# Hybrid linear-attention and causal softmax-attention blocks with butterfly-weight feed-forward layers

A Trainium2 kernel in raw Bass, and a series of changes to it. Each change is traced through the code, then its result is given.

Before the main loop, SP and Pool load weights by DMA (semaphores `wload` and `pre`), and PE, ACT and DVE turn butterfly stage weights into dense feed-forward weights. Every engine then runs its own `Fori(0, B)` loop of 8 trips, one batch element per trip. PE writes matmul results, those of `pv` in `obank` aside, into six PSUM `ring` banks in the fixed order of `psum_order`. A bank counts as full through its `full` semaphore, and from a trip's seventh take on PE retakes it only after the wait that `copied` gives for the key six takes earlier. Ordering between engines is by explicit semaphores: `after(s, k)` gives the target `it * s.per + k`, and DVE, ACT and Pool evacuate, normalise, mask and gate between PE's steps.

## The inputs

The reference program's inputs, by name, type and shape:

~~~text
L0_attn_a_hidden_states: float32 [8, 512, 256]
L0_attn_a_xp_mu: float32 [256]
L0_attn_a_xp_W1: float32 [160, 256]
L0_attn_a_xp_W2: float32 [256, 160]
L0_attn_a_x_bias: float32 [5, 256]
L0_attn_a_r_W: float32 [512, 256]
L0_attn_a_w_A: float32 [64, 256]
L0_attn_a_w_B: float32 [512, 64]
L0_attn_a_w_b: float32 [512]
L0_attn_a_k_W: float32 [512, 256]
L0_attn_a_v_W: float32 [256, 256]
L0_attn_a_g_A: float32 [64, 256]
L0_attn_a_g_B: float32 [256, 64]
L0_attn_a_g_b: float32 [256]
L0_attn_a_bonus: float32 [4, 128]
L0_attn_a_gn_w: float32 [256]
L0_attn_a_gn_b: float32 [256]
L0_attn_a_o_W: float32 [256, 256]
L0_attn_b_ln1_g: float32 [256]
L0_attn_b_ln1_b: float32 [256]
L0_attn_b_Wqkv: float32 [256, 768]
L0_attn_b_bqkv: float32 [768]
L0_attn_b_Wo: float32 [256, 256]
L0_attn_b_bo: float32 [256]
L0_attn_b_ln2_g: float32 [256]
L0_attn_b_ln2_b: float32 [256]
L0_attn_b_W1: float32 [256, 1024]
L0_attn_b_b1: float32 [1024]
L0_attn_b_W2: float32 [1024, 256]
L0_attn_b_b2: float32 [256]
L0_ffn_W_exp: float32 [256, 1024]
L0_ffn_b_exp: float32 [1024]
L0_ffn_up_weights: float32 [10, 512, 2, 2]
L0_ffn_up_bias: float32 [1024]
L0_ffn_down_weights: float32 [10, 512, 2, 2]
L0_ffn_W_con: float32 [1024, 256]
L0_ffn_b_con: float32 [256]
L0_ffn_down_bias: float32 [256]
~~~

## The kernel

This version passes the check below. Parts that the changes do not touch are left out, as marked.

~~~python
from contextlib import ExitStack
import numpy as np
import concourse.bass as bass
from concourse import mybir
F32 = mybir.dt.float32
F32R = mybir.dt.float32r
BF16 = mybir.dt.bfloat16
U16 = mybir.dt.uint16
ALU = mybir.AluOpType
ACT = mybir.ActivationFunctionType
AX_X = mybir.AxisListType.X
P = 128
B, T, D = 8, 512, 256
NT = T // P
NC = D // P
H, DK, DV = 4, 128, 64
LR = 64
NMIX, RMIX = 5, 32
NH, HD = 16, 16
HG = 4
NG = NH // HG
FF = 1024
NF = FF // P
EPS = 1e-5
STAGES = 10
LOW = 7
LEVELS = [0, 1, 2, 4, 8, 16, 32, 64]
MIX_ORDER = [1, 2, 0, 3, 4]
RING = 6
NEG = -1e30
COLS = {}
# ... lines 32 to 37 left out
NCOLS = _at
def psum_order():
    o = [("zt", "A", c) for c in range(NC)] + [("xl", 0), ("xl", 1)]
    def project(n):
        if n == 1:
            return [("wa",)] + [("w", h) for h in range(H)]
        if n == 2:
            return [("k", h) for h in range(H)]
        if n == 0:
            return [("r", h) for h in range(H)]
        if n == 3:
            return [("v", t) for t in range(2)]
        return [("ga",)] + [("g", c) for c in range(NC)]
# ... lines 51 to 58 left out
    def ffn(tag):
        return ([("zt", tag, c) for c in range(NC)] + [("up", tag, m) for m in range(NF)]
                + [("dn", tag, t) for t in range(2)])
# ... lines 62 to 80 left out
def hybrid_kernel(nc, io, out):
# ... lines 82 to 87 left out
    with ExitStack() as ctx:
        def sb(name, shape, dt=F32):
            return ctx.enter_context(nc.sbuf_tensor(name, shape, dt))
        class Sem:
            def __init__(self, name, per):
                self.h = ctx.enter_context(nc.semaphore(name))
                self.name, self.per, self.made = name, per, 0
        sems = []
        def sem(name, per=0):
            s = Sem(name, per)
            sems.append(s)
            return s
        def one(s):
            s.made += 1
            return s.h, 1
# ... lines 103 to 122 left out
        upb = sb("up_bias", [P, NF])
        bias_f = sb("bias_ffn", [P, D])
        bias_o = sb("bias_attn_out", [P, D])
        bias_m = sb("bias_mlp", [P, D])
        bias_v = sb("bias_v", [P, D])
        ident = sb("ident", [P, P])
        masks = sb("masks", [P, 3 + len(LEVELS), P], BF16)
        identb = masks[:, 0, :]
        future = masks[:, 1, :]
        future_t = masks[:, 2, :]
        lmask = masks[:, 3:, :]
        fold = sb("fold", [P, P])
        rope = sb("rope", [P, T])
        x = sb("x", [P, NT, D])
        z = sb("z", [P, NT, D])
        xb = sb("x_plus_bias", [P, NT, D])
        x2 = sb("x_block", [P, NT, D])
        zt = sb("z_t", [P, NC, T + 1])
        delta = sb("delta", [P, NC, T])
        mix = sb("mix", [P, 3, NC, T])
# ... lines 143 to 165 left out
        NPT = 3
# ... lines 167 to 179 left out
        ring = [ctx.enter_context(nc.psum_tensor(f"ring{i}", [P, T], F32)) for i in range(RING)]
        obank = [ctx.enter_context(nc.psum_tensor(f"attn_out{i}", [P, T], F32)) for i in range(2)]
# ... lines 182 to 208 left out
        qf_level = sem("q_level", 7 * H)
        v_ready = sem("v_ready", 2)
        gt_ready = sem("gate_tanh", NC)
        gate_ready = sem("gate_ready", NC)
        a_copied = sem("scores_copied", len(LEVELS) * H)
        gating = sem("dve_gate", 0)
        pool_gate = sem("pool_gate", 0)
        sp_gate = sem("sp_gate", 0)
        kt_ready = sem("k_rows_ready", H)
        state_ready = sem("state_ready", NT - 1)
        gstat = sem("gn_steps", 2 * NT)
        on_ready = sem("o_normed", NT)
        oaff_ready = sem("o_affine", NC)
        og_ready = sem("o_gated", NC)
# ... lines 223 to 233 left out
        rden_ready = sem("rden_ready", NG)
        attn_ready = sem("attn_ready", NG)
        at_ready = sem("attn_t_ready", NC)
        def copied(key):
# ... lines 238 to 281 left out
        pre = sem("biases_ready")
        seeded = sem("seeded")
        flat = big[:, :, :].rearrange("p a t -> p (a t)")
        UW = D + 1
        y_up = flat[:, 0:NF * UW].rearrange("p (t n) -> p t n", t=NF)
        y_up2 = flat[:, NF * UW:2 * NF * UW].rearrange("p (t n) -> p t n", t=NF)
        dflat = mix[:, :, :, :].rearrange("p a c t -> p (a c t)")
        y_dn = flat[:, 2 * NF * UW:2 * NF * UW + NF * D].rearrange("p (t n) -> p t n", t=NF)
        masks_in = flat[:, 2 * NF * UW + NF * D:2 * NF * UW + NF * D + (3 + len(LEVELS)) * P]
        bw = dflat[:, 0:3 * 2 * NF * STAGES].rearrange("p (k w t s) -> p k w t s", k=3, w=2, t=NF)
        perm = dflat[:, 512:512 + LOW * P].rearrange("p (s n) -> p s n", s=LOW)
        bcol = dflat[:, 1408:1408 + 6 * STAGES].rearrange("p (k w s) -> p k w s", k=3, w=2)
        diag = dflat[:, 1536:1536 + 4 * P].rearrange("p (r n) -> p r n", r=4)
        bmat = dflat[:, 2048:2048 + 4 * P].rearrange("p (r n) -> p r n", r=4)
        ystep = v[:, :, :].rearrange("p a b -> p (a b)")[:, 0:4 * D].rearrange("p (r n) -> p r n", r=4)
        y_st = [sb("y_step_up", [P, 2, UW]), ystep[:, 0:2, :]]
        tmp_h = sb("tmp_high", [P, UW])
        bdn = scores[:, :, :, :].rearrange("p h c n -> p (h c n)")[:, 0:NF * D].rearrange("p (t n) -> p t n", t=NF)
        def col(name, i=0):
            return cols[:, COLS[name] + i:COLS[name] + i + 1]
        block = ctx.enter_context(nc.Block())
        dflt = io
        small_loads = [
            (cols[:, :], dflt["cols"]), (ident[:, :], dflt["ident"]), (perm, dflt["perm"]),
            (masks_in, dflt["masks"].rearrange("p s n -> p (s n)")), (bw, dflt["bw"]), (y_dn, dflt["w_con"].rearrange("(t p) n -> p t n", p=P)),
        ]
        def chunked(a):
            return a.rearrange("(c p) n -> p c n", p=P)
        loads = [
            (w1[:, :, :], chunked(dflt["w1"])), (w2a[:, :], dflt["w2"][0:P, :]),
            (w2b[:, :], dflt["w2"][P:P + RMIX, :]), (wr[:, :, :], chunked(dflt["wr"])),
            (wk[:, :, :], chunked(dflt["wk"])), (wv[:, :, :], chunked(dflt["wv"])),
            (wwa[:, :, :], chunked(dflt["wwa"])), (wwb[:, :], dflt["wwb"]),
            (wga[:, :, :], chunked(dflt["wga"])), (wgb[:, :], dflt["wgb"]),
            (wo[:, :, :], chunked(dflt["wo"])), (wq_b[:, :, :], chunked(dflt["wq_b"])),
            (wk_b[:, :, :], chunked(dflt["wk_b"])), (wv_b[:, :, :], chunked(dflt["wv_b"])),
            (wo_b[:, :, :], chunked(dflt["wo_b"])), (wm1[:, :, :], chunked(dflt["wm1"])),
            (wm2[:, :, :], chunked(dflt["wm2"])), (fold[:, :], dflt["fold"]), (rope[:, :], dflt["rope"]),
        ]
        for tile, name in ((bias_f, "b_con"), (xb[:, 0, :], "down_b"), (bias_o, "bo"), (bias_m, "b2"),
                           (bias_v, "bv")):
            dst = tile[:, :] if name != "down_b" else tile
            loads.append((dst, dflt[name].rearrange("(a n) -> a n", a=1).to_broadcast([P, D])))
        N_SMALL, N_LOADS = len(small_loads), len(loads)
        w_up_dram = dflt["w_exp_t"].rearrange("(t p) n -> t p n", p=P)
        x_dram = dflt["x"].rearrange("b (t p) d -> b p t d", p=P)
        out_dram = out.rearrange("b (t p) d -> b p t d", p=P)
        @block.sync
        def _(sp):
            for dst, src in small_loads:
                sp.dma_start(dst, src).then_inc(wload.h, 16)
            with sp.Fori(0, NF) as t:
                sp.wait_ge(bl_ev[0].h, t * LOW + 1)
                sp.dma_start(y_st[0][:, 0, :], w_up_dram[t]).then_inc(bl_in.h, 16)
            with sp.Fori(0, B) as it:
                sp.dma_start(x[:, :, :], x_dram[it]).then_inc(x_in.h, 16)
                sp.wait_ge(x_ready.h, it * x_ready.per + 8)
                sp.dma_start(out_dram[it], x[:, :, :]).then_inc(x_out.h, 16)
                sp.wait_ge(x_out.h, it * 16 + 16)
                sp.sem_inc(sp_gate.h, 1)
        @block.gpsimd
        def _(pool):
            for n, (dst, src) in enumerate(loads):
                pool.dma_start(dst, src).then_inc(pre.h, 16)
            nc.gpsimd.memset(zt[:, :, :], 0.0).then_inc(*one(consts))
            nc.gpsimd.memset(scores[:, :, :, :], 0.0).then_inc(*one(consts))
# ... lines 348 to 351 left out
            nc.gpsimd.memset(power[:, 1, :], -0.5).then_inc(*one(consts))
            pool.wait_ge(pre.h, 16 * N_LOADS)
            nc.gpsimd.tensor_tensor(bias_f[:, :], bias_f[:, :], xb[:, 0, :], ALU.add).then_inc(*one(consts))
            pool.wait_ge(consts.h, 8)
            pool.wait_ge(bt_ev.h, NC * NF)
            with pool.Fori(0, B) as it:
                def after(s, k):
                    return s.h, it * s.per + k
                def bank_full(key):
                    return after(full[bank_of[key]], use_of[key] + 1)
                def rsqrt(ready, var, dst):
                    pool.wait_ge(*ready)
                    nc.gpsimd.tensor_tensor(rstd[:, dst, :], var, power[:, 0, :], ALU.add).then_inc(*one(rs_step))
                    pool.wait_ge(*after(rs_step, rs_step.made))
                    nc.gpsimd.tensor_tensor(rstd[:, dst, :], rstd[:, dst, :], power[:, 1, :], ALU.pow) \
                        .then_inc(*one(rs_ready))
                rsqrt(after(lns, 2 * NT), mv[:, :, 1], 0)
                for c in range(NC):
                    pool.wait_ge(*after(zt_ready, c + 1))
                    nc.gpsimd.tensor_tensor(delta[:, c, :], zt[:, c, 0:T], zt[:, c, 1:T + 1],
                                            ALU.subtract).then_inc(*one(delta_ready))
                for a, n in enumerate(MIX_ORDER):
                    for c in range(NC):
                        pool.wait_ge(*after(mixd_ready, a * NC + c + 1))
                        nc.gpsimd.tensor_tensor(mix[:, a % 3, c, :], mix[:, a % 3, c, :], zt[:, c, 1:T + 1],
                                                ALU.add).then_inc(*one(mix_ready))
                    if n == 1:
                        for lv in range(1, 8):
                            if lv == 1:
                                pool.wait_ge(*after(dec_ready, H))
                            else:
                                pool.wait_ge(*after(tree_ready, lv - 1))
                            pairs = dblk[lv - 1].rearrange("p h (m two) -> p h m two", two=2)
                            nc.gpsimd.tensor_tensor(dblk[lv], pairs[:, :, :, 0], pairs[:, :, :, 1],
                                                    ALU.mult).then_inc(*one(tree_ready))
                for h in range(H):
                    pool.wait_ge(*after(qf_ready, h + 1))
                    pool.sem_inc(pool_gate.h, 1)
                    nc.gpsimd.tensor_scalar(qu[:, h, :], qf[:, h, :], col("bonus", h), None,
                                            ALU.mult).then_inc(*one(qu_ready))
                pool.wait_ge(*after(tree_ready, 7))
                for lv in range(1, 8):
                    s = LEVELS[lv]
                    for h in range(H):
                        pool.wait_ge(*bank_full(("A", lv, h)))
                        if lv > 1:
                            pool.wait_ge(*after(kg_level, (lv - 2) * H + h + 1))
                        kv = kg[:, h, :].rearrange("p (m two s) -> p m two s", two=2, s=s)[:, :, 0, :]
                        dv = dblk[lv - 1][:, h, :].rearrange("p (m two) -> p m two", two=2)[:, :, 1]
                        nc.gpsimd.tensor_tensor(kv, kv, dv.unsqueeze(2).to_broadcast([P, T // (2 * s), s]),
                                                ALU.mult).then_inc(*one(kg_level))
                rsqrt(after(gstat, 2 * NT), mv[:, :, 1], 0)
                for c in range(NC):
                    pool.wait_ge(*after(oaff_ready, c + 1))
                    pool.wait_ge(*after(gate_ready, c + 1))
                    nc.gpsimd.tensor_tensor(ogate[:, c, :], ogate[:, c, :], gate[:, c, :],
                                            ALU.mult).then_inc(*one(og_ready))
                def plus(out_, a_, bias):
                    return nc.gpsimd.tensor_tensor(out_, a_, bias[:, :].unsqueeze(1).to_broadcast([P, NT, D]),
                                                   ALU.add)
                pool.wait_ge(*after(x_ready, 2))
                rsqrt(after(lns, 4 * NT), mv[:, :, 1], 0)
                plus(xb[:, :, :], x[:, :, :], bias_f).then_inc(*one(xb_ready))
                rsqrt(after(lns, 6 * NT), mv[:, :, 1], 0)
                rsqrt(after(lnb, 2), rstd[:, 1, :], 2)
                pool.wait_ge(*after(z_ready, 3 * NT))
                pool.wait_ge(*after(x_ready, 4))
                plus(xb[:, :, :], z[:, :, :], bias_o).then_inc(*one(xb_ready))
                for t in range(NG):
                    for i, src in enumerate((qp, kp)):
                        pool.wait_ge(*after(qp_ready, 2 * t + i + 1))
                        if t >= 2:
                            pool.wait_ge(*bank_full(("S", t - 2, HG - 1, 2)))
                        pool.sem_inc(pool_gate.h, 1)
                        nc.gpsimd.tensor_copy(rqk[:, t % 2, i, :], src[:, t, :]).then_inc(*one(rqk_ready))
                pool.wait_ge(*after(x2_ready, 2))
                rsqrt(after(lns, 8 * NT), mv[:, :, 1], 0)
                nc.gpsimd.tensor_tensor(xb[:, :, :], x[:, :, :], x2[:, :, :], ALU.add).then_inc(*one(xs_step))
                pool.wait_ge(*after(xs_step, 1))
                plus(xb[:, :, :], xb[:, :, :], bias_m).then_inc(*one(xb_ready))
                pool.wait_ge(*after(x_ready, 6))
                rsqrt(after(lns, 10 * NT), mv[:, :, 1], 0)
                plus(xb[:, :, :], x[:, :, :], bias_f).then_inc(*one(xb_ready))
        @block.scalar
        def _(act):
            with act.Fori(0, NF) as t:
                act.wait_ge(bl_cols.h, t + 1)
                for s in range(LOW):
# ... lines 440 to 447 left out
                    if s < LOW - 1:
                        nc.scalar.activation(y_st[0][:, (s + 1) % 2, :], ring[s % 2][:, 0:UW],
                                             ACT.Copy).then_inc(bl_ev[0].h, 1)
                    else:
# ... lines 452 to 460 left out
            with act.Fori(0, B) as it:
                def after(s, k):
                    return s.h, it * s.per + k
                def bank_full(key):
                    return after(full[bank_of[key]], use_of[key] + 1)
                def bank(key):
                    return ring[bank_of[key]]
                def turned(tag, scale=None, bias=None):
                    for c in range(NC):
                        act.wait_ge(*bank_full(("zt", tag, c)))
                        if scale is None:
                            ins = nc.scalar.activation(zt[:, c, 1:T + 1], bank(("zt", tag, c))[:, :], ACT.Copy)
                        else:
                            ins = nc.scalar.activation(zt[:, c, 1:T + 1], bank(("zt", tag, c))[:, :],
                                                       ACT.Identity, scale=col(scale, c), bias=col(bias, c))
                        ins.then_inc(*one(zt_ready))
                def evac(key, dst, done, func=ACT.Copy, rows=P, **kw):
                    act.wait_ge(*bank_full(key))
                    nc.scalar.activation(dst, bank(key)[0:rows, :], func, **kw).then_inc(*one(done))
# ... lines 480 to 506 left out
                def gelus(tag, bias):
                    for m in range(NF):
                        evac(("up", tag, m), gelu[:, m, :], gelu_ready, ACT.Gelu, bias=bias(m))
# ... lines 510 to 522 left out
                for t in range(NG):
                    for g in range(HG):
                        n = t * HG + g
                        if n >= NPT:
                            act.wait_ge(*after(pt_used, n - NPT + 1))
                        for i, (lo, hi) in enumerate(((0, 512), (512, 1024), (1024, 1280))):
                            key = ("ST", t, g, i)
                            act.wait_ge(*bank_full(key))
                            nc.scalar.activation(pt[:, n % NPT, lo:hi], bank(key)[:, 0:hi - lo], ACT.Exp,
                                                 scale=HD ** -0.5).then_inc(*one(pt_ready))
                for c in range(NC):
# ... lines 534 to 537 left out
                gelus("G", lambda m: upb[:, m:m + 1])
        @block.vector
        def _(dve):
            for i in range(3):
                dve.sem_inc(bl_mat.h, 1)
            dve.wait_ge(wload.h, 16 * N_SMALL)
            nc.vector.tensor_copy(masks[:, :, :].rearrange("p s n -> p (s n)"), masks_in).then_inc(*one(seeded))
            high = [0]
            def high_stage(src, dst, width, which, kind, s):
                m = 1 << (s - LOW)
                for t in range(NF):
                    if high[0] >= 1:
                        dve.wait_ge(bh_s.h, high[0])
                    high[0] += 1
                    nc.vector.tensor_scalar(tmp_h[:, 0:width], src[:, t, 0:width], bw[:, 0, which, t, s:s + 1], None,
                                            ALU.mult).then_inc(bh_t.h, 1)
                    dve.wait_ge(bh_t.h, high[0])
                    nc.vector.scalar_tensor_tensor(out=dst[:, t, 0:width], in0=src[:, t ^ m, 0:width],
                                                   scalar=bw[:, kind, which, t, s:s + 1], in1=tmp_h[:, 0:width],
                                                   op0=ALU.mult, op1=ALU.add).then_inc(bh_s.h, 1)
            dn_tmp = y_up
            dn_cur = y_dn
            for s in range(STAGES - 1, LOW - 1, -1):
                nxt = {STAGES - 1: dn_tmp, STAGES - 2: y_dn, LOW: bdn}[s]
                if s == LOW:
                    dve.wait_ge(consts.h, 2)
# ... lines 564 to 566 left out
            HDN = high[0]
            dve.sem_inc(bl_ev[0].h, 1)
            with dve.Fori(0, NF) as t:
                nc.vector.tensor_copy(bcol.rearrange("p k w s -> p (k w) s"),
# ... lines 571 to 573 left out
                for s in range(LOW):
# ... lines 575 to 589 left out
                    else:
                        nc.vector.tensor_copy(wdn[:, bass.ds(t, 1), :],
                                              ring[2 + s % 2][:, 0:D].unsqueeze(1)).then_inc(bl_ev[1].h, 1)
            dve.wait_ge(bl_ev[0].h, NF * LOW + 1)
            high_stage(y_up, y_up2, UW, 0, 1, LOW)
            high_stage(y_up2, y_up, UW, 0, 1, LOW + 1)
            high_stage(y_up, y_up2, UW, 0, 1, LOW + 2)
            dve.wait_ge(bh_s.h, high[0])
            for m in range(NF):
                ins = nc.vector.tensor_tensor(upb[:, m:m + 1], y_up2[:, m, D:UW], col("up_b", m), ALU.add)
            ins.then_inc(*one(seeded))
            dve.wait_ge(bt_ev.h, NC * NF)
            dve.wait_ge(consts.h, 8)
            dve.wait_ge(pre.h, 16 * N_LOADS)
            with dve.Fori(0, B) as it:
                def after(s, k):
                    return s.h, it * s.per + k
                def bank_full(key):
                    return after(full[bank_of[key]], use_of[key] + 1)
                def bank(key):
                    return ring[bank_of[key]]
                nln = [0]
                def layer_norm(src, ready, block=False):
                    base = nln[0] * 2 * NT
                    for t in range(NT):
                        dve.wait_ge(*ready(t))
                        nc.vector.bn_stats(stats[:, t, :], src[:, t, :]).then_inc(*one(lns))
                    dve.wait_ge(*after(lns, base + NT))
                    dve.sem_inc(gating.h, 1)
                    for t in range(NT):
                        nc.vector.bn_aggr(mv[:, t, :], stats[:, t, :]).then_inc(*one(lns))
                    dve.wait_ge(*after(rs_ready, (1, 3, 4, 6, 7)[nln[0]]))
                    for t in range(NT):
                        nc.vector.tensor_scalar(z[:, t, :], src[:, t, :], mv[:, t, 0:1], rstd[:, 0, t:t + 1],
                                                ALU.subtract, ALU.mult).then_inc(*one(z_ready))
                    if block:
                        nc.vector.tensor_tensor(rstd[:, 1, :], rstd[:, 0, :], rstd[:, 0, :],
# ... lines 627 to 631 left out
                def add_back(keys, res, dst, done):
                    for t, key in enumerate(keys):
                        dve.wait_ge(*bank_full(key))
                        nc.vector.tensor_tensor(dst[:, 2 * t:2 * t + 2, :].rearrange("p a b -> p (a b)"),
                                                bank(key)[:, :],
                                                res[:, 2 * t:2 * t + 2, :].rearrange("p a b -> p (a b)"),
                                                ALU.add).then_inc(*one(done))
# ... lines 639 to 661 left out
                for lv, s in enumerate(LEVELS):
                    for h in range(H):
                        key = ("A", lv, h)
                        dve.wait_ge(*bank_full(key))
                        if lv >= 1:
                            dve.wait_ge(*after(a_copied, (lv - 1) * H + h + 1))
                        dve.sem_inc(gating.h, 1)
                        nc.vector.copy_predicated(scores[:, h, :, :],
                                                  lmask[:, lv, :].bitcast(U16).unsqueeze(1).to_broadcast([P, NT, P]),
                                                  bank(key)[:, :].rearrange("p (c n) -> p c n", c=NT)) \
                            .then_inc(*one(a_copied))
                        if lv >= 1:
                            if lv > 1:
                                dve.wait_ge(*after(qf_level, (lv - 2) * H + h + 1))
                            qv = qf[:, h, :].rearrange("p (m two s) -> p m two s", two=2, s=s)[:, :, 1, :]
                            dv = dblk[lv - 1][:, h, :].rearrange("p (m two) -> p m two", two=2)[:, :, 0]
                            nc.vector.tensor_tensor(qv, qv, dv.unsqueeze(2).to_broadcast([P, T // (2 * s), s]),
                                                    ALU.mult).then_inc(*one(qf_level))
                for c in range(NT - 1):
# ... lines 681 to 690 left out
                                in1=bank(key)[:, h * DV:(h + 1) * DV], op0=ALU.mult, op1=ALU.add)
                        ins.then_inc(*one(state_ready))
                for t in range(NT):
                    dve.wait_ge(*bank_full(("o", t // 2)))
                    nc.vector.bn_stats(stats[:, t, :], bank(("o", t // 2))[:, (t % 2) * D:(t % 2 + 1) * D]) \
                        .then_inc(*one(gstat))
                dve.wait_ge(*after(gstat, NT))
                dve.sem_inc(gating.h, 1)
                for t in range(NT):
                    nc.vector.bn_aggr(mv[:, t, :], stats[:, t, :]).then_inc(*one(gstat))
                dve.wait_ge(*after(rs_ready, 2))
                for t in range(NT):
                    nc.vector.tensor_scalar(on[:, t, :], bank(("o", t // 2))[:, (t % 2) * D:(t % 2 + 1) * D],
                                            mv[:, t, 0:1], rstd[:, 0, t:t + 1], ALU.subtract,
                                            ALU.mult).then_inc(*one(on_ready))
                for t in range(2):
# ... lines 707 to 713 left out
                add_back([("dn", "F", t) for t in range(2)], xb, x, x_ready)
                layer_norm(x, lambda t: after(x_ready, 2 + t // 2 + 1), block=True)
                for t in range(NG):
                    for i, (name, b) in enumerate((("q", "bq"), ("kk", "bk"))):
# ... lines 718 to 734 left out
                def row_max(t, g):
                    c = 32 * g + HD
                    n = (t * HG + g) * 4
                    if t >= 2 and g == 0:
                        dve.wait_ge(*bank_full(("mt", t - 2)))
                    for i, (qt, lo, hi) in enumerate(((3, 0, 512), (2, 0, 384), (0, 384, 512), (1, 0, 256))):
                        b = (0, 1, 1, 2)[i]
                        key = ("S", t, g, b)
                        dve.wait_ge(*bank_full(key))
                        nc.vector.tensor_reduce(maxes[:, t % 2, qt, c:c + 1], bank(key)[:, lo:hi], AX_X,
                                                ALU.max).then_inc(*one(maxs))
                def normalised(t):
                    dve.wait_ge(*after(pt_used, HG * (t + 1)))
                    ob = obank[t % 2][:, 0:NT * HG * (HD + 1)].rearrange("p (q g e) -> p q g e", q=NT, g=HG)
                    if t >= 1:
                        dve.wait_ge(*after(attn_ready, t))
                    nc.vector.reciprocal(rden[:, :, :], ob[:, :, :, HD]).then_inc(*one(rden_ready))
                    dve.wait_ge(*after(rden_ready, t + 1))
                    nc.vector.tensor_tensor(
                        attn[:, :, 64 * t:64 * t + 64].rearrange("p q (g d) -> p q g d", g=HG), ob[:, :, :, 0:HD],
                        rden[:, :, :].unsqueeze(3).to_broadcast([P, NT, HG, HD]), ALU.mult) \
                        .then_inc(*one(attn_ready))
                for g in range(HG):
                    row_max(0, g)
# ... lines 759 to 777 left out
        def _(pe):
            mm = nc.tensor.matmul
            with pe.Fori(0, NF) as t:
                for s in range(LOW):
# ... lines 782 to 784 left out
                    pe.wait_ge(bl_ev[0].h, t * LOW + s + 1)
                    mm(ring[s % 2][:, 0:UW], bmat[:, (2 * s) % 4, :], y_st[0][:, s % 2, :], start=True,
                       stop=True).then_inc(bl_mm[0].h, 1)
                    pe.wait_ge(bl_mat.h, t * 2 * LOW + 2 * s + 3 + 2)
                    if s:
                        pe.wait_ge(bl_ev[1].h, t * LOW + s)
                        src = y_st[1][:, s % 2, :]
                    else:
                        src = bdn[:, bass.ds(t, 1), :].rearrange("p a n -> p (a n)")
                    mm(ring[2 + s % 2][:, 0:D], bmat[:, (2 * s + 1) % 4, :], src, start=True,
                       stop=True).then_inc(bl_mm[1].h, 1)
            pe.wait_ge(bh_s.h, 2 * 3 * NF)
            for m in range(NF):
                for c in range(NC):
                    n = m * NC + c
                    if n >= 4:
                        pe.wait_ge(bt_ev.h, n - 3)
                    nc.tensor.transpose(ring[n % 4][:, 0:P], y_up2[:, m, c * P:(c + 1) * P],
                                        ident[:, :]).then_inc(*one(bt_mm))
            pe.wait_ge(seeded.h, 2)
            pe.wait_ge(pre.h, 16 * N_LOADS)
            pe.wait_ge(consts.h, 8)
            with pe.Fori(0, B) as it:
                def after(s, k):
                    return s.h, it * s.per + k
                count = [0]
                def take(key):
                    assert order[count[0]] == key, (order[count[0]], key)
                    count[0] += 1
                    if count[0] > RING:
                        pe.wait_ge(*after(*copied(order[count[0] - 1 - RING])))
                    return ring[bank_of[key]]
                def filled(key):
                    return one(full[bank_of[key]])
                nln = [0]
                def turn(tag, src, ready):
                    for c in range(NC):
                        ps = take(("zt", tag, c))
                        for t in range(NT):
                            if c == 0:
                                pe.wait_ge(*ready(t))
                            ins = nc.tensor.transpose(ps[:, t * P:(t + 1) * P], src[:, t, c * P:(c + 1) * P],
                                                      ident[:, :])
                        ins.then_inc(*filled(("zt", tag, c)))
                def dense(key, w, lo, hi, src, rows=P):
                    ps = take(key)
                    for c in range(NC):
                        ins = mm(ps[0:hi - lo, :], w[:, c, lo:hi], src[:, c, :], start=(c == 0), stop=(c == NC - 1))
                    ins.then_inc(*filled(key))
                def dense_rows(keys, src, w, nk):
                    for t2, key in enumerate(keys):
                        ps = take(key)
                        for t in range(2):
                            tok = (2 * t2 + t) * P
                            for c in range(nk):
                                ins = mm(ps[:, t * D:(t + 1) * D], src[:, c, tok:tok + P], w[:, c, :],
                                         start=(c == 0), stop=(c == nk - 1))
                        ins.then_inc(*filled(key))
# ... lines 843 to 847 left out
                def low_rank(a, n):
                    pe.wait_ge(*after(xl_ready, 1 if n < 4 else 2))
                    for c in range(NC):
                        ps = take(("x5", n, c))
                        if n < 4:
                            ins = mm(ps[:, :], w2a[32 * n:32 * n + 32, c * P:(c + 1) * P], xl0[32 * n:32 * n + 32, :],
                                     start=True, stop=True)
                        else:
                            ins = mm(ps[:, :], w2b[:, c * P:(c + 1) * P], xl1[:, :], start=True, stop=True)
                        ins.then_inc(*filled(("x5", n, c)))
# ... lines 858 to 908 left out
                for c in range(NT - 1):
# ... lines 910 to 915 left out
                    ins.then_inc(*filled(("s", c)))
                pe.wait_ge(*after(a_copied, len(LEVELS) * H))
                pe.wait_ge(*after(qf_level, 7 * H))
                for c in range(NT):
# ... lines 920 to 940 left out
                def ffn(tag, src, ready, wu, wd):
                    n = {"F": 1, "M": 3, "G": 4}[tag]
                    turn(tag, src, ready)
                    for m in range(NF):
                        if m == 0:
                            pe.wait_ge(*after(zt_ready, (n + 1) * NC))
                        dense(("up", tag, m), wu, m * P, (m + 1) * P, zt[:, :, 1:T + 1])
                    pe.wait_ge(*after(gelu_ready, (nffn[0] + 1) * NF))
                    nffn[0] += 1
                    dense_rows([("dn", tag, t) for t in range(2)], gelu, wd, NF)
# ... lines 951 to 956 left out
                for t in range(NG):
# ... lines 958 to 960 left out
                    for i, name in enumerate(("qf", "kf")):
                        pe.wait_ge(*after(qh_ready, 2 * t + i + 1))
                        ps = take((name, t))
                        mm(ps[:, :], fold[:, :], qh[:, (2 * t + i) % 4, :], start=True, stop=True) \
                            .then_inc(*filled((name, t)))
                dense_rows([("vb", t) for t in range(2)], nrm, wv_b, NC)
                def s_max(t, g):
                    r = slice(32 * g, 32 * g + 32)
                    if g == 0:
                        pe.wait_ge(*after(rqk_ready, 2 * t + 2))
                    for b, parts in enumerate((((3, 0),), ((2, 0), (0, 384)), ((1, 0),))):
                        ps = take(("S", t, g, b))
                        for qt, lo in parts:
                            n = (qt + 1) * P
                            mm(ps[:, lo:lo + n], rqk[r, t % 2, 0, qt * P:(qt + 1) * P], rqk[r, t % 2, 1, 0:n],
                               start=True, stop=False)
                            ins = mm(ps[:, lo + n - P:lo + n], identb, future, start=False, stop=True)
                        ins.then_inc(*filled(("S", t, g, b)))
                def s_exp(t, g):
                    r = slice(32 * g, 32 * g + 32)
                    for b, parts in enumerate((((0, 0),), ((1, 0), (3, 384)), ((2, 0),))):
                        ps = take(("ST", t, g, b))
                        for jt, lo in parts:
                            n = T - jt * P
                            mm(ps[:, lo:lo + n], kp[r, t, jt * P:(jt + 1) * P], qp[r, t, jt * P:T],
                               start=True, stop=False)
                            ins = mm(ps[:, lo:lo + P], identb, future_t, start=False, stop=True)
                        ins.then_inc(*filled(("ST", t, g, b)))
                def pv(t, g):
                    n = t * HG + g
                    if g == 0 and t >= 2:
                        pe.wait_ge(*after(attn_ready, t - 1))
                    pe.wait_ge(*after(pt_ready, 3 * n + 3))
                    base = {0: 0, 1: 512, 3: 896, 2: 1024}
                    for qt in range(NT):
                        lo = (qt * HG + g) * (HD + 1)
                        for jt in range(qt + 1):
                            c = base[jt] + (qt - jt) * P
                            ins = mm(obank[t % 2][:, lo:lo + HD + 1], pt[:, n % NPT, c:c + P],
                                     vaug[:, jt, n, :], start=(jt == 0), stop=(jt == qt))
                    ins.then_inc(*one(pt_used))
# ... lines 1002 to 1020 left out
                pv(NG - 1, HG - 1)
                pe.wait_ge(*after(attn_ready, NG))
                for c in range(NC):
                    ps = take(("aot", c))
# ... lines 1025 to 1034 left out
def layouts(i):
    def c(a):
        return np.ascontiguousarray(a)
    def tiles(a, n):
        return a.reshape(n, P).T
# ... lines 1040 to 1067 left out
    for kind in range(3):
        for name in ("up_weights", "down_weights"):
            w = i[Fn + name]
            byst = []
            for s in range(STAGES):
                S = 1 << s
# ... lines 1074 to 1076 left out
                byst.append(w[s][k, a_, b_])
            parts.append(np.stack(byst, 1).reshape(NF, P, STAGES).transpose(1, 0, 2))
    o["bw"] = c(np.stack(parts, 1).reshape(P, 3, 2, NF, STAGES))
    q = np.arange(P)
    o["ident"] = np.eye(P, dtype=f)
    o["perm"] = c(np.stack([(q[:, None] == (q[None, :] ^ (1 << s))).astype(f) for s in range(LOW)], 1))
    o["fold"] = c(((q[:, None] // 32 == q[None, :] // 32) & (q[None, :] % 32 < HD)
                   & (q[:, None] % HD == q[None, :] % HD)).astype(f))
    freq = (1.0 / 10000.0 ** (np.arange(0, HD, 2, dtype=f) / f(HD))).astype(f)
    ang = np.arange(T, dtype=f)[None, :] * np.concatenate([freq, freq])[:, None]
    sign = np.where(np.arange(HD) < HD // 2, -1.0, 1.0).astype(f)[:, None]
    o["rope"] = c(np.tile(np.concatenate([np.cos(ang), np.sin(ang) * sign], 0).astype(f), (HG, 1)))
    j, k = q[:, None], q[None, :]
    masks = [j == k] + [(j // (2 * s) == k // (2 * s)) & (j // s % 2 == 0) & (k // s % 2 == 1)
                        for s in LEVELS[1:]]
    o["masks"] = c(np.stack([np.eye(P, dtype=f), np.where(k > j, NEG, 0.0), np.where(j > k, NEG, 0.0)]
                           + [m.astype(f) for m in masks], 1).astype(f))
    return o
def kernel(**inputs):
    import concourse.bacc as _bacc
    from concourse.bass_utils import run_bass_kernel_spmd as _run
    nc = _bacc.Bacc("TRN2", target_bir_lowering=False, num_devices=1)
    arrays, io = {}, {}
    for name, a in layouts(inputs).items():
        arrays[f"in_{name}"] = np.ascontiguousarray(a)
        io[name] = nc.dram_tensor(f"in_{name}", a.shape, mybir.dt.from_np(a.dtype), kind="ExternalInput").ap()
    out = nc.dram_tensor("out", (B, T, D), F32, kind="ExternalOutput").ap()
    hybrid_kernel(nc, io, out)
    r = _run(nc, [arrays], core_ids=[0])
    return r.results[0]["out"]
~~~

## The check

Each version is built for the chip and then run in the instruction-level simulator with its race detector on. The run must end, and the outputs must be finite and agree with the reference within bounds. A version can fail by a data race (a PSUM bank conflict among them), a semaphore race, a deadlock, NaN or inf, wrong values, a read of memory that it has not written, or a refusal by the build. The simulator fills memory that was never written with NaN and refuses most reads of bytes that still belong to an earlier tile.

## Change 1, to the kernel above

~~~diff
--- before.py
+++ after.py
@@ -287,7 +287,6 @@
         y_up2 = flat[:, NF * UW:2 * NF * UW].rearrange("p (t n) -> p t n", t=NF)
         dflat = mix[:, :, :, :].rearrange("p a c t -> p (a c t)")
         y_dn = flat[:, 2 * NF * UW:2 * NF * UW + NF * D].rearrange("p (t n) -> p t n", t=NF)
-        masks_in = flat[:, 2 * NF * UW + NF * D:2 * NF * UW + NF * D + (3 + len(LEVELS)) * P]
         bw = dflat[:, 0:3 * 2 * NF * STAGES].rearrange("p (k w t s) -> p k w t s", k=3, w=2, t=NF)
         perm = dflat[:, 512:512 + LOW * P].rearrange("p (s n) -> p s n", s=LOW)
         bcol = dflat[:, 1408:1408 + 6 * STAGES].rearrange("p (k w s) -> p k w s", k=3, w=2)
@@ -303,7 +302,7 @@
         dflt = io
         small_loads = [
             (cols[:, :], dflt["cols"]), (ident[:, :], dflt["ident"]), (perm, dflt["perm"]),
-            (masks_in, dflt["masks"].rearrange("p s n -> p (s n)")), (bw, dflt["bw"]), (y_dn, dflt["w_con"].rearrange("(t p) n -> p t n", p=P)),
+            (bw, dflt["bw"]), (y_dn, dflt["w_con"].rearrange("(t p) n -> p t n", p=P)),
         ]
         def chunked(a):
             return a.rearrange("(c p) n -> p c n", p=P)
@@ -317,6 +316,8 @@
             (wk_b[:, :, :], chunked(dflt["wk_b"])), (wv_b[:, :, :], chunked(dflt["wv_b"])),
             (wo_b[:, :, :], chunked(dflt["wo_b"])), (wm1[:, :, :], chunked(dflt["wm1"])),
             (wm2[:, :, :], chunked(dflt["wm2"])), (fold[:, :], dflt["fold"]), (rope[:, :], dflt["rope"]),
+            (lmask[:, :, :], dflt["lmask"]), (identb[:, :], dflt["identb"]),
+            (future[:, :], dflt["future"]), (future_t[:, :], dflt["future_t"]),
         ]
         for tile, name in ((bias_f, "b_con"), (xb[:, 0, :], "down_b"), (bias_o, "bo"), (bias_m, "b2"),
                            (bias_v, "bv")):
@@ -541,7 +542,6 @@
             for i in range(3):
                 dve.sem_inc(bl_mat.h, 1)
             dve.wait_ge(wload.h, 16 * N_SMALL)
-            nc.vector.tensor_copy(masks[:, :, :].rearrange("p s n -> p (s n)"), masks_in).then_inc(*one(seeded))
             high = [0]
             def high_stage(src, dst, width, which, kind, s):
                 m = 1 << (s - LOW)
@@ -801,7 +801,7 @@
                         pe.wait_ge(bt_ev.h, n - 3)
                     nc.tensor.transpose(ring[n % 4][:, 0:P], y_up2[:, m, c * P:(c + 1) * P],
                                         ident[:, :]).then_inc(*one(bt_mm))
-            pe.wait_ge(seeded.h, 2)
+            pe.wait_ge(seeded.h, 1)
             pe.wait_ge(pre.h, 16 * N_LOADS)
             pe.wait_ge(consts.h, 8)
             with pe.Fori(0, B) as it:
@@ -974,7 +974,7 @@
                             n = (qt + 1) * P
                             mm(ps[:, lo:lo + n], rqk[r, t % 2, 0, qt * P:(qt + 1) * P], rqk[r, t % 2, 1, 0:n],
                                start=True, stop=False)
-                            ins = mm(ps[:, lo + n - P:lo + n], identb, future, start=False, stop=True)
+                            ins = mm(ps[:, lo + n - P:lo + n], identb[:, :], future[:, :], start=False, stop=True)
                         ins.then_inc(*filled(("S", t, g, b)))
                 def s_exp(t, g):
                     r = slice(32 * g, 32 * g + 32)
@@ -984,7 +984,7 @@
                             n = T - jt * P
                             mm(ps[:, lo:lo + n], kp[r, t, jt * P:(jt + 1) * P], qp[r, t, jt * P:T],
                                start=True, stop=False)
-                            ins = mm(ps[:, lo:lo + P], identb, future_t, start=False, stop=True)
+                            ins = mm(ps[:, lo:lo + P], identb[:, :], future_t[:, :], start=False, stop=True)
                         ins.then_inc(*filled(("ST", t, g, b)))
                 def pv(t, g):
                     n = t * HG + g
@@ -1089,8 +1089,12 @@
     j, k = q[:, None], q[None, :]
     masks = [j == k] + [(j // (2 * s) == k // (2 * s)) & (j // s % 2 == 0) & (k // s % 2 == 1)
                         for s in LEVELS[1:]]
-    o["masks"] = c(np.stack([np.eye(P, dtype=f), np.where(k > j, NEG, 0.0), np.where(j > k, NEG, 0.0)]
-                           + [m.astype(f) for m in masks], 1).astype(f))
+    import ml_dtypes
+    bf = ml_dtypes.bfloat16
+    o["lmask"] = c(np.stack(masks, 1).astype(bf))
+    o["identb"] = np.eye(P).astype(bf)
+    o["future"] = np.where(k > j, NEG, 0.0).astype(bf)
+    o["future_t"] = np.where(j > k, NEG, 0.0).astype(bf)
     return o
 def kernel(**inputs):
     import concourse.bacc as _bacc
~~~

The bfloat16 masks are now loaded by four gpsimd DMAs straight into the slices of masks, replacing a float32 load into masks_in and a DVE copy, and PE waits for seeded at 1 instead of 2. Two things are to be checked: whether every reader of masks waits on pre at a count that includes the four new loads, and whether every wait on seeded matches its one remaining increment.

`loads` grows from 24 entries to 28: 23 in the literal and five from the bias loop. `N_LOADS = len(loads)` follows. Each entry runs `pool.dma_start(dst, src).then_inc(pre.h, 16)`, so `pre` ends at 448, and `16 * N_LOADS` is 448. The readers are `copy_predicated` on DVE and `s_max` and `s_exp` on PE, all inside `Fori(0, B)`. Both engines execute their wait on `pre` ahead of that loop. Since 448 is the sum of every increment, no transfer can be outstanding when it is reached. The arrays are bfloat16 like `masks`, and the destinations cover its planes 0, 1, 2 and 3 to 10.

`seeded` was stepped by the `tensor_copy` and by `ins.then_inc(*one(seeded))` after the last of eight `upb` writes. The first is gone, one increment remains, and PE waits for 1.

The shorter `small_loads` has five entries, which give `wload` 80 against a wait of `16 * N_SMALL`, also 80. Each count matches, and each mask plane has landed before it is read.

Verdict: it passes the check.

Result: the version passed the check.

## Change 2, on top of change 1

~~~diff
--- before.py
+++ after.py
@@ -126,13 +126,12 @@
         bias_m = sb("bias_mlp", [P, D])
         bias_v = sb("bias_v", [P, D])
         ident = sb("ident", [P, P])
-        masks = sb("masks", [P, 3 + len(LEVELS), P], BF16)
-        identb = masks[:, 0, :]
-        future = masks[:, 1, :]
-        future_t = masks[:, 2, :]
-        lmask = masks[:, 3:, :]
+        identb = sb("ident_bf16", [P, P], BF16)
+        future = sb("future_keys", [P, P], BF16)
+        future_t = sb("future_keys_t", [P, P], BF16)
         fold = sb("fold", [P, P])
         rope = sb("rope", [P, T])
+        lmask = sb("level_masks", [P, len(LEVELS), P], BF16)
         x = sb("x", [P, NT, D])
         z = sb("z", [P, NT, D])
         xb = sb("x_plus_bias", [P, NT, D])
~~~

The single tensor masks is split into four SBUF tensors, identb, future, future_t and lmask, each with its own name and shape. Two things are to be checked: whether every use of the four names, in loads, copy_predicated, s_max and s_exp, is valid on a tensor as it was on a slice of masks, and whether each new tensor has the shape and dtype of the array loaded into it.

In the version it starts from, each use carries a subscript. The loads name `lmask[:, :, :]`, `identb[:, :]`, `future[:, :]` and `future_t[:, :]`. `copy_predicated` takes `lmask[:, lv, :].bitcast(U16)`, and the mask matmuls take `identb[:, :]` with `future[:, :]` or `future_t[:, :]`. Subscripting a tensor from `sb` gives an access pattern, as subscripting a slice of `masks` did. `lv` runs 0 to 7 over the eight planes of `lmask`, so plane `3 + lv` of the old tensor becomes plane `lv` of the new one, still 128 by 128.

`np.eye(P).astype(bf)` and the two `np.where` arrays are 128 by 128, matching `[P, P]`. `np.stack(masks, 1)` joins 1 + 7 arrays into 128 by 8 by 128, matching `[P, len(LEVELS), P]`. All four tensors are `BF16` and all four arrays bfloat16.

The data take 3 * 256 + 2048 = 2816 bytes per partition, equal to the old 11 * 256. One DMA fills each tensor whole, and `pre` still counts it, at 16 * 28.

Verdict: it passes the check.

Result: the version passed the check.

## Change 3, to the kernel above

~~~diff
--- before.py
+++ after.py
@@ -541,7 +541,6 @@
             for i in range(3):
                 dve.sem_inc(bl_mat.h, 1)
             dve.wait_ge(wload.h, 16 * N_SMALL)
-            nc.vector.tensor_copy(masks[:, :, :].rearrange("p s n -> p (s n)"), masks_in).then_inc(*one(seeded))
             high = [0]
             def high_stage(src, dst, width, which, kind, s):
                 m = 1 << (s - LOW)
@@ -801,7 +800,7 @@
                         pe.wait_ge(bt_ev.h, n - 3)
                     nc.tensor.transpose(ring[n % 4][:, 0:P], y_up2[:, m, c * P:(c + 1) * P],
                                         ident[:, :]).then_inc(*one(bt_mm))
-            pe.wait_ge(seeded.h, 2)
+            pe.wait_ge(seeded.h, 1)
             pe.wait_ge(pre.h, 16 * N_LOADS)
             pe.wait_ge(consts.h, 8)
             with pe.Fori(0, B) as it:
~~~

The DVE tensor_copy from masks_in to masks is removed, and the PE wait on seeded goes from 2 to 1. Two things are to be checked: whether seeded still reaches the count that PE waits for, through the increment after the writes of upb, and whether masks is written before s_max, s_exp and copy_predicated read it.

`seeded` was stepped twice: by the `tensor_copy` into `masks`, and by `ins.then_inc(*one(seeded))` on the last of the eight `upb` writes. One step remains, and `pe.wait_ge(seeded.h, 1)` asks for one. `upb` depends on `y_up2` and `col("up_b", m)`, not on `masks`, so that step still comes and PE passes.

SP still loads the float32 planes into `masks_in`, a range of `big`, and DVE still waits for `wload` at 16 * 6. The deleted instruction was what carried those values into `masks`, converting them to bfloat16. `identb`, `future`, `future_t` and `lmask` are all views of `masks`, so 11 planes are left unwritten.

DVE reads first. At `lv` 0, `h` 0 of trip 0 it waits for the bank of `("A", 0, 0)`, then `copy_predicated` takes `lmask[:, 0, :]`, plane 3 of `masks`. PE reaches planes 0 to 2 in `s_max` and `s_exp` only behind its wait for `a_copied` at 32. The predicate read finds bytes of `masks` that were never written, and on a chip the scores would be selected by leftover data.

Verdict: it reads memory that it has not written, or goes out of bounds.

Result: the version read memory that it had not written, or went out of bounds.

~~~text
RuntimeError: Attempt to read data for sbuf tensor masks (id: 32) accessed memory that's uninitialized
~~~

## Change 4, to the kernel above

~~~diff
--- before.py
+++ after.py
@@ -801,7 +801,7 @@
                         pe.wait_ge(bt_ev.h, n - 3)
                     nc.tensor.transpose(ring[n % 4][:, 0:P], y_up2[:, m, c * P:(c + 1) * P],
                                         ident[:, :]).then_inc(*one(bt_mm))
-            pe.wait_ge(seeded.h, 2)
+            pe.wait_ge(seeded.h, 1)
             pe.wait_ge(pre.h, 16 * N_LOADS)
             pe.wait_ge(consts.h, 8)
             with pe.Fori(0, B) as it:
@@ -974,7 +974,7 @@
                             n = (qt + 1) * P
                             mm(ps[:, lo:lo + n], rqk[r, t % 2, 0, qt * P:(qt + 1) * P], rqk[r, t % 2, 1, 0:n],
                                start=True, stop=False)
-                            ins = mm(ps[:, lo + n - P:lo + n], identb, future, start=False, stop=True)
+                            ins = mm(ps[:, lo + n - P:lo + n], identb[:, :], future[:, :], start=False, stop=True)
                         ins.then_inc(*filled(("S", t, g, b)))
                 def s_exp(t, g):
                     r = slice(32 * g, 32 * g + 32)
~~~

The PE wait on seeded goes from 2 to 1, and s_max passes identb[:, :] and future[:, :] in place of identb and future. Two things are to be checked: whether the first increment of seeded covers all that PE reads from masks, and whether the writes of upb and their reads of y_up2 stay ordered before the Gelu reads and any reuse of big.

DVE steps `seeded` twice. The `tensor_copy` that writes all 11 planes of `masks` stands directly after the `wload` wait. The last `upb` write stands behind `dve.wait_ge(bh_s.h, high[0])` at 48, whose steps DVE's own later instructions make. The value 1 therefore means that the copy is complete, and PE's `identb`, `future` and `future_t` are planes of that tensor. `identb[:, :]` and `future[:, :]` select the whole of the same views.

`upb` is read on ACT by `gelus("G", ...)`, once PE has filled `("up", "G", m)`. PE's `ffn` is defined, and so called, behind `pe.wait_ge(*after(a_copied, len(LEVELS) * H))`. That needs 32 `copy_predicated` steps, which follow the `upb` writes on DVE. The Trainium skill says that VectorE's queue is strict FIFO and that an engine instruction's increment fires on completion.

In the loop, Pool starts with `rsqrt(after(lns, 2 * NT), ...)`, eight DVE steps behind `upb`. PE's first key is `("zt", "A", 0)`, filled by `turn` behind its `ready(t)` wait; that call is left out, but `zt` holds the transpose of `z`, which DVE's `layer_norm` writes. ACT's `turned` and `evac` wait for PE's banks. The reads of `y_up2` come before all of these.

Verdict: it passes the check.

Result: the version passed the check.
